# A change to a kernel

A Trainium2 kernel in raw Bass. Each change is traced through the code before it is run; then its result is given, and at the end why.

## The inputs

The reference program's inputs, by name, type and shape:

~~~text
x: float32 [4, 512, 288]
cond_1152: float32 [4, 288]
L0_cond_P: float32 [288, 64]
L0_cond_W: float32 [2016, 288]
L0_cond_b: float32 [2016]
L1_cond_W_qkv: float32 [288, 864]
L1_cond_b_qkv: float32 [864]
L1_cond_W_proj: float32 [288, 288]
L1_cond_b_proj: float32 [288]
L1_cond_W_fc1: float32 [288, 1152]
L1_cond_b_fc1: float32 [1152]
L1_cond_W_fc2: float32 [1152, 288]
L1_cond_b_fc2: float32 [288]
L1_cond_W_ada: float32 [288, 1728]
L1_cond_b_ada: float32 [1728]
L2_cond_w_qkv: float32 [288, 864]
L2_cond_b_qkv: float32 [864]
L2_cond_w_proj: float32 [288, 288]
L2_cond_b_proj: float32 [288]
L2_cond_qn_g: float32 [18]
L2_cond_qn_b: float32 [18]
L2_cond_kn_g: float32 [18]
L2_cond_kn_b: float32 [18]
L2_cond_w1: float32 [288, 1152]
L2_cond_b1: float32 [1152]
L2_cond_w2: float32 [1152, 288]
L2_cond_b2: float32 [288]
L2_cond_w_ada: float32 [288, 1728]
L2_cond_b_ada: float32 [1728]
L3_cond_w_adaln: float32 [288, 1728]
L3_cond_b_adaln: float32 [1728]
L3_cond_w_qkv: float32 [288, 864]
L3_cond_b_qkv: float32 [864]
L3_cond_w_proj: float32 [288, 288]
L3_cond_b_proj: float32 [288]
L3_cond_w_gate: float32 [288, 4]
L3_cond_w1: float32 [4, 288, 1152]
L3_cond_b1: float32 [4, 1152]
L3_cond_w2: float32 [4, 1152, 288]
L3_cond_b2: float32 [4, 288]
~~~

## The kernel

This version passes the check below. Parts that the changes do not touch are left out, as marked.

~~~python
from contextlib import ExitStack
import numpy as np
import concourse.bass as bass
from concourse import mybir
F32 = mybir.dt.float32
F32R = mybir.dt.float32r
ALU = mybir.AluOpType
ACT = mybir.ActivationFunctionType
AX = mybir.AxisListType.X
B, N, C = 4, 512, 288
H, HD = 16, 18
FF = 4 * C
D = 64
LAYERS = 3
EXPERTS = (1, 1, 4)
TT = N // 128
FT = FF // 128
NM = 3
MROWS = (126, 126, 36)
SCALE = float(HD) ** -0.5
LN_EPS, QK_EPS = 1e-6, 1e-5
VW = HD + 1
PAIRS = [(j, 7 + j) for j in range(7)] + [(14, 15)]
ORDER = [h for pair in PAIRS for h in pair]
NP = len(PAIRS)
PASSES = ((0, 0), (1, 1), (0, 2), (1, 3), (2, 0), (3, 1), (4, 4))
KROWS = (128, 128, 128, 128, 96)
QR0, QR1, QR2, QROW = 0, HD, 2 * HD, 3 * HD
HALF = 64
PLACED = 16 * 12
STEPS = 4 * B
SQUARINGS, DEGREE = 14, 6
ROUNDS = DEGREE - 1 + SQUARINGS
EBASE = [sum(EXPERTS[:l]) for l in range(LAYERS + 1)]
BANK = ("ln", "q", "k", "v", "qtok", "ktok", "max", "proj")
PLAIN = (
    [(2, "ln", 1, 2), (4, "q", 1, 0), (5, "q", 1, 1), (6, "q", 1, 2), (7, "k", 1, 0)],
    [(0, "k", 1, 1), (3, "k", 1, 2), (4, "proj", -1, 0), (6, "proj", -1, 1)],
    [(0, "proj", -1, 2), (2, "proj", -1, 3), (4, "v", 1, 0), (6, "v", 1, 1)] + [(4 + t, "stats", 2, t) for t in range(TT)],
    [(0, "v", 1, 2), (0, "mean", 2, 0), (2, "v", 1, 3), (2, "scale", 2, 0), (3, "scale", 2, 1), (4, "ln", 2, 0),
     (6, "ln", 2, 1)])
NORMED = (
# ... lines 43 to 50 left out
def query_unit(i):
    return i // 8, 1 - i % 2, i % 8 // 2
def key_unit(u):
    return u % 4 // 2, u % 2, u // 4
def plan(layer, s):
    b, g = divmod(s, 4)
    out = [(1, "max", s + 1, 0)] if s + 1 < STEPS else []
    if s > 0:
        out += [(u, "out", s - 1, k) for k, u in enumerate((1, 2, 2, 3))]
    if s == STEPS - 2:
        out += [(2 * t, "stats2", 0, t) for t in range(TT)]
    if s == STEPS - 1:
        out += [(0, "mean2", 0, 0), (4, "scale2", 0, 0), (5, "scale2", 0, 1)]
    out += [(u, kind, b + d, k) for u, kind, d, k in (NORMED if layer == 1 else PLAIN)[g] if 0 <= b + d < B]
    return sorted(out, key=lambda x: x[0])
def prologue(layer):
    def norm(b):
        return [("stats", b, t) for t in range(TT)] + [("mean", b, 0), ("scale", b, 0), ("scale", b, 1)]
    out = (norm(0) if layer == 0 else []) + [("split", 0, 0)] + [("ln", 0, c) for c in range(3)] + [("zero", 0, 0)]
    if layer == 1:
        out += [(qk + kind, 0, t) for qk in "qk" for t in range(TT) for kind in ("tok", "var")]
    else:
        out += norm(1)
    out += [(qk, 0, i) for qk in "qk" for i in range(NM)] + [("v", 0, t) for t in range(TT)]
    return out + (norm(1) if layer == 1 else [])
def warm_up(layer):
    out = [(17, "max", 0, 0)] + [(2 + 2 * c, "ln", 1, c) for c in range(3 if layer == 1 else 2)]
    if layer == 1:
        at = 9
        for kind, t in [("q", t) for t in range(TT)] + [("k", 0), ("k", 1)]:
            out.append((at, kind + "tok", 1, t))
            at += 3
            if (kind, t) != ("k", 1):
                out.append((at, kind + "var", 1, t))
    return sorted(out, key=lambda x: x[0])
EPILOGUE = [("out", STEPS - 1, k) for k in range(4)] + [("proj", B - 1, t) for t in range(TT)]
def all_order(layer):
    seq = prologue(layer) + [x[1:] for x in warm_up(layer)]
    for s in range(STEPS):
        seq += [x[1:] for x in plan(layer, s)]
    return seq + EPILOGUE
def misc_order(layer):
    return [key for key in all_order(layer) if key[0] in BANK]
def norm_plan(layer, b, f):
    if f == 1 and EXPERTS[layer] > 1:
        return [("gate", b, 0)]
    if f >= 6 and b + 1 < B:
        return [("ln", b + 1, f - 6)]
    return []
def norm_order(layer):
    seq = [("ln", 0, c) for c in range(3)]
    for b in range(B):
        for f_ in range(FT):
            seq += norm_plan(layer, b, f_)
    return seq
def number(orders):
    out, n = [], 0
    for seq in orders:
        out.append({key: n + i for i, key in enumerate(seq)})
        n += len(seq)
    return out
def build(nc, a, out):
    with ExitStack() as ctx:
        def sb(name, shape, dt=F32, where=ctx):
            return where.enter_context(nc.sbuf_tensor(name, shape, dt))
        ps = ctx.enter_context(nc.psum_tensor("ps", [128, 8, 512], F32))
        gate_rows = nc.dram_tensor("gate_rows", (LAYERS, B, 2, C), F32).ap()
        X = sb("X", [128, B * TT, C])
        ident = sb("ident", [128, 128])
        ada = sb("ada", [128, LAYERS, 3, 4, B])
        stats = sb("stats", [128, TT, 6])
        mv = sb("mv", [128, TT, 2])
        var4 = sb("var4", [128, TT])
        rowt0 = sb("rowt0", [128, TT])
        rstd = sb("rstd", [128, TT])
        neghalf = sb("neghalf", [128, H])
        xn = sb("xn", [128, TT, C + 64])
        act32 = sb("act32", [128, 2, N])
        gbc = sb("gbc", [128, B, C])
        rowt = sb("rowt", [128, TT, C])
        p0 = ExitStack()
        Psb = sb("Psb", [128, 3, D], F32, p0)
        PTz = sb("PT", [128, C], F32, p0)
        PT = PTz[0:D, :]
# ... lines 135 to 139 left out
        WA = sb("WA", [128, LAYERS, 3, 6 * C], F32, p0)
# ... lines 141 to 144 left out
        T = Tz[0:D, :]
        GIz = sb("GI", [128, 2 * D], F32, p0)
        GI = GIz[0:D, :]
        below = sb("below", [D, D], F32, p0)
        RG = sb("RG", [D, 2, D], F32, p0)
        NB = sb("NB", [D, D], F32, p0)
        small = sb("small", [D, 2, 8], F32, p0)
        plushalf = sb("plushalf", [D, 1], F32, p0)
        RT = sb("RT", [D, D], F32, p0)
# ... lines 154 to 156 left out
        BB, EF = BBz[0:D], EFz[0:D]
        ident2 = sb("ident2", [128, D], F32, p0)
        XT = sb("XT", [128, 3, N], F32, p0)
        YTz = sb("YT", [128, B, N], F32, p0)
        YT = YTz[0:D]
# ... lines 162 to 166 left out
        pa = ExitStack()
        Q3 = sb("Q3", [128, 2, NP, N], F32R, pa)
        K3 = sb("K3", [128, 2, NP, N], F32R, pa)
        stage = sb("stage", [126, 2, 2, NM, N], F32R, pa)
        Pr = sb("Pr", [128, 2, 4, N], F32, pa)
        V = sb("V", [128, 2, TT, 320], F32, pa)
        HQ = sb("HQ", [128, 5, N], F32R, pa)
        WQ = sb("WQ", [128, 5, 3 * C], F32R, pa)
        mrow, onerow = HQ[96:100, 4, :], WQ[96:97, 4, 0:N]
        WP = sb("WP", [128, 4, C], F32, pa)
# ... lines 177 to 180 left out
        squares = sb("squares", [128, C], F32, pa)
        qkcol = sb("qkcol", [126, 2, NM, 2], F32, pa)
        vrow = sb("vrow", [128, C], F32, pa)
        prow = sb("prow", [128, C], F32, pa)
        negmax = sb("negmax", [128, 2, TT, 4], F32, pa)
        QN = sb("QN", [128, TT, C], F32, pa)
# ... lines 187 to 191 left out
        HM = sb("HM", [128, B, 5, N], F32R, pm)
# ... lines 193 to 196 left out
        G = sb("G", [128, 3, 2, N], F32R, pm)
# ... lines 198 to 208 left out
        def sem(name):
            return ctx.enter_context(nc.semaphore(name))
# ... lines 211 to 260 left out
        a_free = sem("a_free")
        b_full = sem("b_full")
        b_free = sem("b_free")
        av_done = sem("av_done")
# ... lines 265 to 268 left out
        mrow_in = sem("mrow_in")
        staged = sem("staged")
        qk_var = sem("qk_var")
        qk_sum = sem("qk_sum")
# ... lines 273 to 278 left out
        wg_in = sem("wg_in")
        wg_split = sem("wg_split")
        f_full = sem("f_full")
        f_free = sem("f_free")
        g_ready = sem("g_ready")
        g_used = sem("g_used")
        acc_full = sem("acc_full")
        acc_free = sem("acc_free")
        norm_full = sem("norm_full")
        norm_free = sem("norm_free")
        hm_ready = sem("hm_ready")
        logits = sem("logits")
        cw_exp = sem("cw_exp")
        phase_over = sem("phase_over")
        out_done = sem("out_done")
        qk_in = [sem(f"qk_in{j}") for j in range(NP)]
        ones_set = sem("ones_set")
        ones_in = sem("ones_in")
        MISC = number([misc_order(l) for l in range(LAYERS)])
        NORM = number([norm_order(l) for l in range(LAYERS)])
        held = []
        for l in range(LAYERS):
            held += [(l, "att", *k) for k in misc_order(l) if k[0] in ("ln", "q", "k")]
            held += [(l, "mlp", *k) for k in norm_order(l) if k[0] == "ln"]
        HELD = {k: i for i, k in enumerate(held)}
        def shared(l, key):
            first = [k for k in prologue(l) if k[0] in BANK]
            return 6 if tuple(key) in first and first.index(tuple(key)) % 2 else 7
        steps = [0]
        def step():
            steps[0] += 1
            return steps[0]
        pool_steps = [0]
        def pool_step():
            pool_steps[0] += 1
            return pool_steps[0]
        def phase_begin(eng, k):
            eng.wait_ge(phase_over, 5 * k)
        def phase_end(eng):
            eng.sem_inc(phase_over, 1)
        def parts(dst, c):
            if c < 2:
                return dst[:, c, :], dst[:, 2 + c, :], slice(0, 128)
            return dst[0:96, 4, :], dst[32:64, 4, :], slice(32, 64)
        def low_of(eng, kind, i, k, h):
            if kind == "ln":
                hi, lo, rows = parts(HQ, k)
                high = hi if k < 2 else HQ[32:64, 4, :]
                return eng.tensor_tensor(lo, act32[rows, h % 2, :], high.bitcast(F32), ALU.subtract)
            rows, qk = MROWS[k], "qk".index(kind)
            return eng.tensor_tensor(stage[0:rows, qk, 1, k, :], act32[0:rows, h % 2, :],
                                     stage[0:rows, qk, 0, k, :].bitcast(F32), ALU.subtract)
        def two_banks(l, key):
            first = [k for k in prologue(l) if k[0] in BANK]
            return key in first[1:] and all(k[0] in ("ln", "q", "k") for k in (key, first[first.index(key) - 1]))
        def low_engine(l, kind, i):
            return "vector" if l == 1 or (kind == "ln" and i == 0) else "pool"
        def bc3(ap, n):
            return ap.unsqueeze(1).broadcast_to([ap.shape[0], n, ap.shape[1]])
        block = ctx.enter_context(nc.Block())
        @block.sync
        def _(sp):
# ... lines 341 to 359 left out
            phase_end(sp)
            def load3(dst, src, landed):
                sp.dma_start(dst[:, 0:2, :], src[0:256, :].rearrange("(s p) n -> p s n", p=128)).then_inc(landed, 16)
                for r in range(3):
                    sp.dma_start(dst[32 * r:32 * r + 32, 2, :], src[256:C, :]).then_inc(landed, 16)
            def wide(src):
                return src.broadcast_to([128, C])
            for l in range(LAYERS):
                phase_begin(sp, 2 * l + 1)
                load3(RawQ, a["w_qkv"][l], wq_in)
                sp.dma_start(WP[:, :, :], a["w_proj"][l]).then_inc(wp_in, 16)
                sp.dma_start(qkcol[:, :, :, :], a["qkcol"][l]).then_inc(wp_in, 16)
                sp.dma_start(vrow[:, :], wide(a["vrow"][l:l + 1])).then_inc(wp_in, 16)
                sp.dma_start(prow[:, :], wide(a["prow"][l:l + 1])).then_inc(wp_in, 16)
                for i in range(2):
                    sp.dma_start(qkrow[:, i, :], wide(a["qkrow"][l, i:i + 1])).then_inc(wp_in, 16)
                for b in range(B):
                    sp.dma_start(gbc[:, b, :], wide(gate_rows[l, b, 0:1, :])).then_inc(gate_in, 16)
                sp.wait_ge(ones_set, l + 1)
                for half in range(2):
                    row = HALF * half + QROW
                    sp.dma_start(
                        K3[row:row + 1, :, :, :].rearrange("p z h n -> p (z h) n").bitcast(F32),
                        onerow.bitcast(F32).unsqueeze(1).broadcast_to([1, 2 * NP, N])).then_inc(ones_in, 16)
                def place(b, p, which=(0, 1)):
                    if b > 1:
                        sp.wait_ge(b_full, 16 * (STEPS * l + 4 * (b - 2) + p // 2 + 1))
                    for qk in which:
                        dst = (Q3, K3)[qk]
                        for half, h in enumerate(PAIRS[p]):
                            m, j = divmod(h, 7)
                            for r, part in ((QR0, 0), (QR1, 1 - qk), (QR2, qk)):
                                at = HALF * half + r
                                sp.dma_start(
                                    dst[at:at + HD, b % 2, p, :].bitcast(F32),
                                    stage[HD * j:HD * j + HD, qk, part, m, :].bitcast(F32)).then_inc(qk_in[p], 16)
                def place_max(s):
                    sp.wait_ge(misc_free, MISC[l]["max", s, 0] + 1)
                    for i in range(4):
                        row = HALF * (i % 2) + QROW
                        sp.dma_start(
                            Q3[row:row + 1, s // 4 % 2, 2 * (s % 4) + i // 2, :].bitcast(F32),
                            HQ[96 + i:97 + i, 4, :].bitcast(F32)).then_inc(mrow_in, 16)
                sp.wait_ge(staged, 6 * 4 * l + 3)
                for p in range(2):
                    place(0, p, (0,))
                sp.wait_ge(staged, 6 * (4 * l + 1))
                for p in range(2):
                    place(0, p, (1,))
                for p in range(2, NP):
                    place(0, p)
                place_max(0)
                for s in range(STEPS):
                    b, g = divmod(s, 4)
                    if g == 0 and b > 0:
                        place(b, 6)
                        place(b, 7)
                    if s + 1 < STEPS:
                        place_max(s + 1)
                    if b + 1 < B:
                        if g == 1:
                            sp.wait_ge(staged, 6 * (4 * l + b + 2))
                            place(b + 1, 0)
                            place(b + 1, 1)
                        if g == 2:
                            place(b + 1, 2)
                            place(b + 1, 3)
                        if g == 3:
                            place(b + 1, 4)
                            place(b + 1, 5)
                phase_end(sp)
                phase_begin(sp, 2 * l + 2)
                E = EXPERTS[l]
                for e in range(E):
                    for q in range(6):
                        n = 6 * (EBASE[l] + e) + q
                        if n >= 3:
                            sp.wait_ge(w_split, 2 * (n - 2))
                        if q < 2:
                            sp.dma_start(raw[:, n % 3, :], a[f"w1_{l}"][e, 128 * q:128 * q + 128, :]).then_inc(w_raw[n % 3], 16)
                        elif q == 2:
                            for r in range(3):
                                sp.dma_start(raw[32 * r:32 * r + 32, n % 3, :], a[f"w1_{l}"][e, 256:C, :]).then_inc(w_raw[n % 3], 16)
                        else:
                            k = 3 * (q - 3)
# ... lines 445 to 460 left out
        def wg_in_total(l):
            n = 0
            for k in range(l + 1):
                n += 1 + EXPERTS[k] + B + (4 if EXPERTS[k] > 1 else 0)
            return 16 * n
        def raw_total(n):
            return 16 * ((2, 2, 4)[n % 3] * (n // 6) + (1, 1, 3, 2, 2, 4)[n % 6])
        @block.gpsimd
        def _(pool):
# ... lines 470 to 488 left out
            def norm_root(i):
                pool.wait_ge(var_ready, i + 1)
                pool.tensor_scalar(var4[:, :], mv[:, :, 1], LN_EPS, None, ALU.add).then_inc(pool_done, 1)
                pool.wait_ge(pool_done, pool_step())
                pool.tensor_tensor(rstd[:, :], var4[:, :], neghalf[:, 0:TT], ALU.pow).then_inc(rstd_ready, 1)
                pool.wait_ge(rstd_ready, i + 1)
            def heads_of(qk):
                return rowt[:, :, :] if qk else QN[:, :, :]
            def per_head(x):
                return x.unsqueeze(2).broadcast_to([128, x.shape[1], HD])
            def center(qk, b, t):
                n = 2 * TT * b + TT * qk + t
                x = heads_of(qk)[:, t, :]
                pool.wait_ge(qk_sum, n + 1)
                pool.tensor_scalar(qstat[:, 1, t, :], qstat[:, 0, t, :], 1.0 / HD, None, ALU.mult).then_inc(pool_done, 1)
                pool.wait_ge(pool_done, pool_step())
                xh = x.rearrange("p (h e) -> p h e", e=HD)
                pool.tensor_tensor(xh, xh, per_head(qstat[:, 1, t, :]), ALU.subtract).then_inc(pool_done, 1)
                pool.wait_ge(pool_done, pool_step())
                if n > 0:
                    pool.wait_ge(qk_var, n)
                pool.tensor_tensor(squares[:, :], x, x, ALU.mult).then_inc(qk_sq, 1)
            def head_roots(qk, b, t):
                n = 2 * TT * b + TT * qk + t
                v, r = qstat[:, 2, t, :], qstat[:, 3, t, :]
                pool.wait_ge(qk_var, n + 1)
                pool.tensor_scalar(v, v, 1.0 / HD, QK_EPS, ALU.mult, ALU.add).then_inc(pool_done, 1)
                pool.wait_ge(pool_done, pool_step())
                if b == 0:
# ... lines 518 to 520 left out
                pool.wait_ge(pool_done, pool_step())
                x = heads_of(qk)[:, t, :].rearrange("p (h e) -> p h e", e=HD)
                pool.tensor_tensor(x, x, per_head(r), ALU.mult).then_inc(qn_ready, 1)
                pool.wait_ge(qn_ready, n + 1)
            for l in range(LAYERS):
# ... lines 526 to 531 left out
                for kind, b, k in all_order(l):
# ... lines 533 to 536 left out
                    if kind in ("ln", "q", "k") and low_engine(l, kind, b) == "pool":
                        pool.wait_ge(misc_free, MISC[l][kind, b, k] + 1)
                        low_of(pool, kind, b, k, HELD[l, "att", kind, b, k]).then_inc(act_split if kind == "ln" else staged, 1)
                        if kind == "ln":
                            pool.wait_ge(act_split, 3 * (4 * l + b) + k + 1)
                        else:
                            pool.wait_ge(staged, 6 * (4 * l + b) + 3 * "qk".index(kind) + k + 1)
                    if kind in ("qtok", "ktok") and b > 0:
                        center("qk".index(kind[0]), b, k)
# ... lines 546 to 563 left out
        def _(dve):
# ... lines 565 to 583 left out
            def reduce_gram(j):
                k, r, m = j % 2, small[:, j % 2, 0:1], small[:, j % 2, 2:3]
                row = ps[0:D, k, 0:2 * D]
                dve.wait_ge(bc_g, j + 1)
                dve.reciprocal(r, row[:, j:j + 1]).then_inc(dve_done, 1)
                dve.wait_ge(dve_done, step())
                dve.scalar_tensor_tensor(out=m, in0=GI[:, j:j + 1], scalar=r, in1=below[:, j:j + 1],
                                         op0=ALU.mult, op1=ALU.mult).then_inc(dve_done, 1)
                dve.wait_ge(dve_done, step())
                dve.scalar_tensor_tensor(out=GI[:, :], in0=row, scalar=m, in1=GI[:, :],
                                         op0=ALU.mult, op1=ALU.add).then_inc(gi_upd, 1)
                dve.tensor_copy(RG[:, k, :], row[:, 0:D]).then_inc(n2_ready, 1)
# ... lines 596 to 619 left out
            def skew_add():
                dve.wait_ge(skew_mm, 1)
                dve.tensor_tensor(Up[:, :, :], ps[0:D, 6, 0:B * D].rearrange("p (b j) -> p b j", b=B),
                                  bc3(bsk[:, :], B), ALU.add).then_inc(up_ready, 1)
            def skew_scale():
                dve.wait_ge(skew_t, 1)
                dve.wait_ge(up_ready, 1)
                dve.scalar_tensor_tensor(out=Up[:, :, :], in0=ps[0:D, 7, 0:B * D].rearrange("p (b j) -> p b j", b=B),
                                         scalar=-1.0, in1=Up[:, :, :], op0=ALU.mult, op1=ALU.add).then_inc(dve_done, 1)
                dve.wait_ge(dve_done, step())
                sc = 2.0 ** -SQUARINGS
                for i, x in enumerate((sc, -sc)):
                    dve.tensor_scalar(BB[:, i, :, :], Up[:, :, :], x, None, ALU.mult).then_inc(skew_done, 1)
                    dve.tensor_scalar(EF[:, 0, i, :, :], Up[:, :, :], x / DEGREE, None, ALU.mult).then_inc(skew_done, 1)
# ... lines 634 to 678 left out
            def norm_stats(b, t):
                dve.bn_stats(stats[:, t, :], X[:, TT * b + t, :]).then_inc(dve_done, 1)
                step()
            def norm_mean():
                dve.wait_ge(dve_done, steps[0])
                for t in range(TT):
                    dve.bn_aggr(mv[:, t, :], stats[:, t, :]).then_inc(dve_done, 1)
                    step()
                dve.wait_ge(dve_done, steps[0])
                dve.tensor_copy(rowt0[:, 0:TT], mv[:, :, 0]).then_inc(var_ready, 1)
            def norm_scale(i, b, tiles):
                dve.wait_ge(rstd_ready, i + 1)
                for t in tiles:
                    dve.tensor_scalar(xn[:, t, 0:C], X[:, TT * b + t, :], mv[:, t, 0:1], rstd[:, t:t + 1],
                                      ALU.subtract, ALU.mult).then_inc(dve_done, 1)
                    step()
                dve.wait_ge(dve_done, steps[0])
                for r in range(2):
                    dve.tensor_copy(xn[:, tiles[0]:tiles[-1] + 1, C + 32 * r:C + 32 * r + 32],
                                    xn[:, tiles[0]:tiles[-1] + 1, C - 32:C]).then_inc(xn_ready, 1)
            def norm(i, b, free):
                for t in range(TT):
                    norm_stats(b, t)
                norm_mean()
                free()
                norm_scale(i, b, (0, 1))
                norm_scale(i, b, (2, 3))
            def split_weights(dst, src, c):
                if c < 2:
                    dve.tensor_copy(dst[:, c, :], src[:, :]).then_inc(dve_done, 1)
                    dve.wait_ge(dve_done, step())
                    return dve.tensor_tensor(dst[:, 2 + c, :], src[:, :], dst[:, c, :].bitcast(F32), ALU.subtract)
                dve.tensor_copy(dst[0:96, 4, :], src[0:96, :]).then_inc(dve_done, 1)
                dve.wait_ge(dve_done, step())
                return dve.tensor_tensor(dst[64:96, 4, :], src[64:96, :], dst[64:96, 4, :].bitcast(F32), ALU.subtract)
            for l in range(LAYERS):
                M, W = MISC[l], NORM[l]
                phase_begin(dve, 2 * l + 1)
                def heads_of(qk):
                    return rowt[:, :, :] if qk else QN[:, :, :]
                def work(kind, i, k):
# ... lines 720 to 732 left out
                    if kind == "out":
# ... lines 734 to 738 left out
                        elif k == 1:
                            dve.wait_ge(o_out, STEPS * l + i + 1)
                            dve.reciprocal(rsum[:, :], oTok[:, :, HD]).then_inc(o_rec, 1)
                        elif k == 2:
                            dve.wait_ge(o_rec, STEPS * l + i + 1)
# ... lines 744 to 751 left out
                    if kind in ("qvar", "kvar"):
# ... lines 753 to 756 left out
                        if i == 0:
                            dve.wait_ge(qk_sum, v + 1)
                            dve.tensor_scalar(qstat[:, 1, k, :], qstat[:, 0, k, :], 1.0 / HD, None, ALU.mult).then_inc(dve_done, 1)
                            dve.wait_ge(dve_done, step())
                            dve.tensor_tensor(x, x, qstat[:, 1, k, :].unsqueeze(2).broadcast_to([128, H, HD]),
# ... lines 762 to 798 left out
                    if kind in ("ln", "q", "k"):
                        if low_engine(l, kind, i) == "vector":
                            dve.wait_ge(misc_free, n + 1)
                            low_of(dve, kind, i, k, HELD[l, "att", kind, i, k]).then_inc(act_split if kind == "ln" else staged, 1)
                        return
                    dve.wait_ge(misc_full, n + 1)
                    bank = ps[:, shared(l, (kind, i, k)), :]
                    if kind == "v":
# ... lines 807 to 811 left out
                        dve.tensor_tensor(
                            V[:, i % 2, k, 0:H * VW].rearrange("p (h e) -> p h e", e=VW)[:, :, 0:HD],
                            bank[:, 0:C].rearrange("p (h e) -> p h e", e=HD),
                            vrow[:, :].rearrange("p (h e) -> p h e", e=HD), ALU.add).then_inc(misc_free, 1)
                    elif kind == "proj":
                        x = ptmp[:, :]
# ... lines 818 to 824 left out
                    elif kind in ("qtok", "ktok"):
                        qk = "qk".index(kind[0])
                        t = heads_of(qk)[:, k, :]
                        if k == 0 and i > 0:
                            dve.wait_ge(misc_full, M["qk"[qk], i - 1, NM - 1] + 1)
                        dve.tensor_tensor(t, bank[:, 0:C], qkrow[:, qk, :], ALU.add).then_inc(misc_free, 1)
                        dve.wait_ge(misc_free, n + 1)
                        dve.tensor_reduce(qstat[:, 0, k, :], t.rearrange("p (h e) -> p h e", e=HD),
                                          AX, ALU.add).then_inc(qk_sum, 1)
                def negmax_unit(s, i):
                    n = 16 * (STEPS * l + s) + i
                    if i == 0 and s >= 2:
                        dve.wait_ge(misc_full, M["max", s - 2, 0] + 1)
                    dve.wait_ge(a_full, n + 1)
                    pair, half, t = query_unit(i)
                    h = 2 * pair + half
                    dve.tensor_reduce(negmax[:, s % 2, t, h:h + 1], ps[:, 3 + n % 3, :],
                                      AX, ALU.max, negate=True).then_inc(a_free, 1)
# ... lines 843 to 862 left out
                E = EXPERTS[l]
                def mlp_norm(b):
                    def free():
                        dve.wait_ge(norm_full, W["ln", b - 1, 2] + 1)
                    norm(8 * l + 4 + b, b, free)
# ... lines 868 to 892 left out
                def split_hidden(n):
                    dve.wait_ge(f_free, n + 1)
                    if n >= 3:
                        U, ft = divmod(n - 3, FT)
                        if ft < FT - 1:
                            dve.wait_ge(g_used, (FT - 1) * U + ft + 1)
                        else:
                            dve.wait_ge(acc_full, TT * (U + 1))
                    x, k = g32[:, n % 2, :], n % 3
                    dve.tensor_copy(G[:, k, 0, :], x).then_inc(g_ready, 1)
                    dve.wait_ge(g_ready, 2 * n + 1)
                    dve.tensor_tensor(G[:, k, 1, :], x, G[:, k, 0, :].bitcast(F32), ALU.subtract).then_inc(g_ready, 1)
# ... lines 905 to 935 left out
                    def w(i, j):
                        p = pairs.index((i, j))
                        return wins[:, :, p:p + 1]
# ... lines 939 to 961 left out
                def weigh(b):
                    dve.wait_ge(cw_exp, b + 1)
                    dve.tensor_tensor(tmp4[:, 1, :, :], tmp4[:, 1, :, :], chosen[:, :, :], ALU.mult).then_inc(dve_done, 1)
                    dve.wait_ge(dve_done, step())
                    dve.tensor_reduce(top[:, 0, :], tmp4[:, 1, :, :], AX, ALU.add).then_inc(dve_done, 1)
                    dve.wait_ge(dve_done, step())
                    dve.reciprocal(top[:, 1, :], top[:, 0, :]).then_inc(dve_done, 1)
                    dve.wait_ge(dve_done, step())
                    dve.tensor_tensor(cw[:, b, :, :], tmp4[:, 1, :, :],
                                      top[:, 1, :].unsqueeze(2).broadcast_to([128, TT, 4]), ALU.mult).then_inc(dve_done, 1)
                    dve.wait_ge(dve_done, step())
# ... lines 973 to 981 left out
                for v, (e, b) in enumerate(units):
                    U = B * EBASE[l] + v
                    for ft in range(FT):
                        if e == 0:
# ... lines 986 to 990 left out
                            if E > 1 and ft == 3:
                                weigh(b)
                        if v == len(units) - 1 and ft == 5 and l + 1 < LAYERS:
                            norm(8 * (l + 1), 0, lambda: dve.wait_ge(norm_full, W["ln", B - 1, 2] + 1))
                        split_hidden(FT * U + ft)
                        if ft == 1 and v > 0:
                            finish(U - 1, *units[v - 1])
                        if e + 1 < E and b > 0 and ft in (3, 6):
                            piece(e + 1, 2 * (b - 1) + (ft == 6))
                finish(B * EBASE[l] + len(units) - 1, *units[-1])
                phase_end(dve)
        @block.scalar
        def _(act):
            act.wait_ge(p_in, 96)
            act.activation(cexp[:, :, :], ccol[:, :, :], ACT.Exp, scale=-1.0).then_inc(silu_exp, 1)
            def xt_copy(b, c):
                n = 3 * b + c
                rows = 128 if c < 2 else 32
                act.wait_ge(xt_mm, n + 1)
                if b > 0:
                    act.wait_ge(y_mm, b)
                act.activation(XT[0:rows, c, :], ps[0:rows, 4, :], ACT.Copy).then_inc(xt_ev, 1)
            def y_copy(b):
                act.wait_ge(y_mm, b + 1)
                act.activation(YT[:, b, :], ps[0:D, 5, :], ACT.Copy).then_inc(y_ev, 1)
            def exp_copy(r):
                act.wait_ge(exp_mm, 2 * r + 2)
                k = 1.0 / (DEGREE - 1 - r) if r < DEGREE - 1 else 1.0
                act.activation(EF[:, (r + 1) % 2].rearrange("p x b j -> p (x b j)"), ps[0:D, 6, :],
                               ACT.Copy, scale=k).then_inc(exp_ev, 1)
# ... lines 1021 to 1037 left out
            def hold(where, l, key):
                h = HELD[(l, where, *key)]
                if h >= 2:
                    pl, pw, *pk = held[h - 2]
                    if pw == "mlp":
                        act.wait_ge(hm_ready, 3 * (4 * pl + pk[1]) + pk[2] + 1)
                    elif pk[0] == "ln":
                        act.wait_ge(act_split, 3 * (4 * pl + pk[1]) + pk[2] + 1)
                    else:
                        act.wait_ge(staged, 6 * (4 * pl + pk[1]) + 3 * "qk".index(pk[0]) + pk[2] + 1)
                return act32[:, h % 2, :]
            for l in range(LAYERS):
                M, W = MISC[l], NORM[l]
                phase_begin(act, 2 * l + 1)
                def work(kind, i, k):
# ... lines 1053 to 1057 left out
                        act.activation(mrow, ps[0:4, 7, :], ACT.Copy).then_inc(misc_free, 1)
                    elif kind == "ln":
                        act.wait_ge(misc_full, n + 1)
                        rows = 128 if k < 2 else 96
                        if k == 0 and i > 0:
                            act.wait_ge(misc_full, M["v", i - 1, TT - 1] + 1)
                        shift, scale = ada[0:rows, l, k, 0, i:i + 1], ada[0:rows, l, k, 1, i:i + 1]
                        dst = hold("att", l, (kind, i, k))
                        act.activation(dst[0:rows, :], ps[0:rows, shared(l, (kind, i, k)), :], ACT.Identity, bias=shift, scale=scale)
                        act.activation(parts(HQ, k)[0], ps[0:rows, shared(l, (kind, i, k)), :], ACT.Identity,
                                       bias=shift, scale=scale).then_inc(misc_free, 1)
                    elif kind in ("q", "k"):
                        act.wait_ge(misc_full, n + 1)
                        rows, qk = MROWS[k], "qk".index(kind)
                        if kind == "q" and k == 0 and i > 0:
                            for placed in qk_in:
                                act.wait_ge(placed, PLACED * (4 * l + i))
                        if kind == "q" and k == 0 and i == 0:
                            act.wait_ge(wp_in, 96 * (l + 1))
                        dst = hold("att", l, (kind, i, k))
                        bias, scale = qkcol[0:rows, qk, k, 1:2], qkcol[0:rows, qk, k, 0:1] if l == 1 else 1.0
                        act.activation(dst[0:rows, :], ps[0:rows, shared(l, (kind, i, k)), :], ACT.Identity, bias=bias, scale=scale)
                        act.activation(stage[0:rows, qk, 0, k, :], ps[0:rows, shared(l, (kind, i, k)), :], ACT.Identity,
                                       bias=bias, scale=scale).then_inc(misc_free, 1)
                def exp_unit(s, u):
                    n, v = 16 * (STEPS * l + s) + u, 4 * (STEPS * l + s) + u // 4
                    if n == 16 * STEPS * l:
                        act.wait_ge(wq_split, 3 * (l + 1))
                    act.wait_ge(b_full, n + 1)
                    if u % 4 == 0 and v >= 2:
                        act.wait_ge(av_done, v - 1)
                    act.activation(Pr[:, (u // 4) % 2, u % 4, :], ps[:, n % 3, :], ACT.Exp, scale=SCALE).then_inc(b_free, 1)
# ... lines 1090 to 1101 left out
                E = EXPERTS[l]
                gelu = ACT.Gelu if l == 1 else ACT.Gelu_apprx_tanh
                def take_norm(b, c):
                    rows = 128 if c < 2 else 96
                    act.wait_ge(norm_full, W["ln", b, c] + 1)
                    dst = hold("mlp", l, ("ln", b, c))
                    shift, scale = ada[0:rows, l, c, 2, b:b + 1], ada[0:rows, l, c, 3, b:b + 1]
                    act.activation(dst[0:rows, :], ps[0:rows, 7, :], ACT.Identity, bias=shift, scale=scale)
                    act.activation(parts(HM[:, b], c)[0], ps[0:rows, 7, :], ACT.Identity,
                                   bias=shift, scale=scale).then_inc(norm_free, 1)
# ... lines 1112 to 1114 left out
                for v in range(E * B):
                    e, b = divmod(v, B)
                    for ft in range(FT):
                        n = FT * (B * EBASE[l] + v) + ft
# ... lines 1119 to 1132 left out
        def _(pe):
            mm = pe.matmul
            KD = (128, 128, 32)
# ... lines 1136 to 1141 left out
            def spread_gram(j):
                pe.wait_ge(gi_upd, j + 1)
                if j >= 2:
                    pe.wait_ge(n2_ready, j - 1)
                k = j % 2
                mm(ps[0:D, k, 0:2 * D], ident[:, j:j + 1].broadcast_to([128, D]), GIz[:, :],
                   start=True, stop=True).then_inc(bc_g, 1)
            def spread_top(j):
                if j > 0:
                    pe.wait_ge(t_upd, j)
                k = j % 2
                mm(ps[0:D, 2 + k, 0:D], ident[:, j:j + 1].broadcast_to([128, D]), Tz[:, :],
                   start=True, stop=True).then_inc(bc_t, 1)
            def x_transpose(b, c):
                n = 3 * b + c
                pe.wait_ge(x_in, 16 * B)
                if n > 0:
                    pe.wait_ge(xt_ev, n)
                for t in range(TT):
                    ins = pe.transpose(ps[0:KD[c], 4, 128 * t:128 * t + 128], X[:, TT * b + t, 128 * c:128 * c + KD[c]],
                                       ident[:, :])
                ins.then_inc(xt_mm, 1)
            def y_product(b):
                pe.wait_ge(xt_ev, 3 * b + 3)
                if b > 0:
                    pe.wait_ge(y_ev, b)
                for c in range(3):
                    ins = mm(ps[0:D, 5, :], Psb[0:KD[c], c, :], XT[0:KD[c], c, :], start=c == 0, stop=c == 2)
                ins.then_inc(y_mm, 1)
            def skew_columns(j0, j1):
                pe.wait_ge(w_in, 32)
                pe.wait_ge(silu_done, 1)
                pe.wait_ge(skew_zero, 1)
                o = ps[0:D, 6, 0:B * D].rearrange("p (b j) -> p b j", b=B)
                for j in range(j0, j1):
                    at = j * (j - 1) // 2
                    for c in range(3):
                        ins = mm(o[0:j, :, j], Wsk[0:KD[c], c, at:at + j], csil[0:KD[c], c, :], start=c == 0, stop=c == 2)
                if j1 == D:
                    ins.then_inc(skew_mm, 1)
            def skew_transpose():
                pe.wait_ge(up_ready, 1)
                for b in range(B):
                    ins = pe.transpose(ps[0:D, 7, D * b:D * b + D], Up[:, b, :], ident[0:D, 0:D])
                ins.then_inc(skew_t, 1)
# ... lines 1187 to 1261 left out
            def seven(o, lhs, rhs):
                for p in range(7):
                    w, h = PASSES[p]
                    ins = mm(o, lhs(w, h, KROWS[w]), rhs(w, h, KROWS[w]), start=p == 0, stop=p == 6)
                return ins
            for l in range(LAYERS):
                M, W = MISC[l], NORM[l]
                phase_begin(pe, 2 * l + 1)
                def work(kind, i, k):
# ... lines 1271 to 1279 left out
                    elif kind in ("q", "k") and l == 1:
# ... lines 1281 to 1283 left out
                        for t in range(TT):
                            ins = pe.transpose(bank[0:MROWS[k], 128 * t:128 * t + 128], src[:, t, 126 * k:126 * k + MROWS[k]],
                                               ident[:, :])
                    elif kind in ("q", "k"):
                        pe.wait_ge(act_split, 3 * (4 * l + i) + 3)
                        pe.wait_ge(wq_split, 3 * (l + 1))
                        at = C * "qk".index(kind) + 126 * k
                        ins = seven(bank[0:MROWS[k], :], lambda w, h, r: WQ[0:r, w, at:at + MROWS[k]],
                                    lambda w, h, r: HQ[0:r, h, :])
                    elif kind in ("v", "qtok", "ktok"):
# ... lines 1294 to 1298 left out
                    elif kind == "max":
                        pe.wait_ge(a_free, 16 * (STEPS * l + i + 1))
                        for t in range(TT):
                            ins = pe.transpose(bank[0:4, 128 * t:128 * t + 128], negmax[:, i % 2, t, :], ident[:, :])
                    elif kind == "proj":
                        pe.wait_ge(wp_in, 96 * (l + 1))
                        pe.wait_ge(ot_ready, STEPS * l + 4 * i + 4)
                        for g in range(4):
                            ins = mm(bank[:, 0:C], oT[:, (4 * i + g) % 5, 128 * k:128 * k + 128], WP[:, g, :],
                                     start=g == 0, stop=g == 3)
                    ins.then_inc(misc_full, 1)
                def query_scores(s, i):
                    n = 16 * (STEPS * l + s) + i
                    pair, half, t = query_unit(i)
                    p, z, at = 2 * (s % 4) + pair, s // 4 % 2, HALF * half
                    if i % 8 == 0:
                        pe.wait_ge(qk_in[p], PLACED * (4 * l + s // 4 + 1))
                    if n >= 3:
                        pe.wait_ge(a_free, n - 2)
                    mm(ps[:, 3 + n % 3, :], Q3[at:at + QROW, z, p, 128 * t:128 * t + 128], K3[at:at + QROW, z, p, :],
                       start=True, stop=True).then_inc(a_full, 1)
                def key_scores(s, u):
                    n = 16 * (STEPS * l + s) + u
                    if u == 0:
                        pe.wait_ge(mrow_in, 64 * (STEPS * l + s + 1))
                        if s == 0:
                            pe.wait_ge(ones_in, 32 * (l + 1))
                    if n >= 3:
                        pe.wait_ge(b_free, n - 2)
                    pair, half, t = key_unit(u)
                    p, z, at = 2 * (s % 4) + pair, s // 4 % 2, HALF * half
                    mm(ps[:, n % 3, :], K3[at:at + QROW + 1, z, p, 128 * t:128 * t + 128], Q3[at:at + QROW + 1, z, p, :],
                       start=True, stop=True).then_inc(b_full, 1)
                def values(s, t):
                    n = STEPS * l + s
                    pe.wait_ge(b_free, 16 * n + 4 * t + 4)
                    if t == 0:
                        pe.wait_ge(misc_free, M["v", s // 4, TT - 1] + 1)
                        if n > 0:
                            pe.wait_ge(o_out, n)
                    for i in range(4):
                        at = VW * (4 * (s % 4) + i)
                        ins = mm(ps[32 * i:32 * i + 32, 6, :], V[:, s // 4 % 2, t, at:at + 32], Pr[:, t % 2, i, :],
                                 start=t == 0, stop=t == TT - 1)
                    ins.then_inc(av_done, 1)
# ... lines 1344 to 1370 left out
                E = EXPERTS[l]
# ... lines 1372 to 1387 left out
                def hidden(e, b, ft):
                    n, k = FT * (B * (EBASE[l] + e) + b) + ft, (EBASE[l] + e) % 2
                    if ft == 0:
                        pe.wait_ge(hm_ready, 3 * (4 * l + b) + 3)
                        pe.wait_ge(w_split, 12 * (EBASE[l] + e) + 6)
                    if n >= 3:
                        pe.wait_ge(f_free, n - 2)
                    seven(ps[:, 4 + n % 3, :], lambda w, h, r: W1[0:r, k, w, 128 * ft:128 * ft + 128],
                          lambda w, h, r: HM[0:r, b, h, :]).then_inc(f_full, 1)
                def back(e, b, ft):
# ... lines 1398 to 1402 left out
                    for t in range(TT):
                        if ft == 0 and U > 0:
                            pe.wait_ge(acc_free, TT * (U - 1) + t + 1)
                        for p, (x, w) in enumerate(((0, 0), (1, 0), (0, 1))):
                            ins = mm(ps[:, t, 0:C], G[:, n % 3, x, 128 * t:128 * t + 128], W2[:, k, w, ft, :],
                                     start=ft == 0 and p == 0, stop=ft == FT - 1 and p == 2)
# ... lines 1409 to 1414 left out
                tiles = [(e, b, ft) for e in range(E) for b in range(B) for ft in range(FT)]
                for v, (e, b, ft) in enumerate(tiles):
                    if e == 0:
                        for key in norm_plan(l, b, ft):
# ... lines 1419 to 1425 left out
BACKGROUND = sorted(
# ... lines 1427 to 1431 left out
_INS = (["x", "P", "PT", "Wsk", "bsk", "cond", "ada_bcol", "ada_brow", "ada_w", "w_qkv", "w_proj", "qkcol", "vrow",
         "prow", "qkrow", "w_gate"] + [f"{n}_{l}" for l in range(LAYERS) for n in ("w1", "b1", "w2", "b2")])
def layout(inputs):
    g = {k: np.asarray(v) for k, v in inputs.items()}
    L = (dict(ada="L1_cond_W_ada", ba="L1_cond_b_ada", wq="L1_cond_W_qkv", bq="L1_cond_b_qkv", wp="L1_cond_W_proj",
# ... lines 1437 to 1462 left out
    for l in range(LAYERS):
# ... lines 1464 to 1479 left out
        for qk in range(2):
            for m in range(NM):
                r = MROWS[m]
                if l == 1:
                    o["qkcol"][l, :r, qk, m, 0] = np.tile(g["L2_cond_qn_g" if qk == 0 else "L2_cond_kn_g"], r // HD)
                    o["qkcol"][l, :r, qk, m, 1] = np.tile(g["L2_cond_qn_b" if qk == 0 else "L2_cond_kn_b"], r // HD)
# ... lines 1486 to 1488 left out
        E = EXPERTS[l]
# ... lines 1490 to 1495 left out
def kernel(**inputs):
    import concourse.bacc as bacc
    from concourse.bass_utils import run_bass_kernel_spmd
    nc = bacc.Bacc("TRN2", target_bir_lowering=False, num_devices=1)
    data = layout(inputs)
    arrays = {f"in_{k}": data[k] for k in _INS}
    aps = {k: nc.dram_tensor(f"in_{k}", data[k].shape, F32, kind="ExternalInput").ap() for k in _INS}
    result = nc.dram_tensor("out_0", (B, N, C), F32, kind="ExternalOutput").ap()
    build(nc, aps, result)
    r = run_bass_kernel_spmd(nc, [arrays], core_ids=[0])
    return r.results[0]["out_0"]
~~~

## The check

Each version is built for the chip and then run in the instruction-level simulator with its race detector on. The run must end, and the outputs must be finite and agree with the reference within bounds. A version can fail by a data race, a semaphore race, a deadlock, NaN or inf, wrong values, a read of memory that it has not written, or a refusal by the build. The simulator fills memory that was never written with NaN and refuses most reads of bytes that still belong to an earlier tile.

## Change 1, to the kernel above

~~~diff
--- before.py
+++ after.py
@@ -20,9 +20,8 @@
 SCALE = float(HD) ** -0.5
 LN_EPS, QK_EPS = 1e-6, 1e-5
 VW = HD + 1
-PAIRS = [(j, 7 + j) for j in range(7)] + [(14, 15)]
-ORDER = [h for pair in PAIRS for h in pair]
-NP = len(PAIRS)
+NP = H // 2
+ORDER = [h for p in range(NP) for h in (p, NP + p)]
 PASSES = ((0, 0), (1, 1), (0, 2), (1, 3), (2, 0), (3, 1), (4, 4))
 KROWS = (128, 128, 128, 128, 96)
 QR0, QR1, QR2, QROW = 0, HD, 2 * HD, 3 * HD
@@ -115,6 +114,7 @@
             return where.enter_context(nc.sbuf_tensor(name, shape, dt))
         ps = ctx.enter_context(nc.psum_tensor("ps", [128, 8, 512], F32))
         gate_rows = nc.dram_tensor("gate_rows", (LAYERS, B, 2, C), F32).ap()
+        heads_t = nc.dram_tensor("heads_t", (B, 2, 2, H, HD, N), F32).ap()
         X = sb("X", [128, B * TT, C])
         ident = sb("ident", [128, 128])
         ada = sb("ada", [128, LAYERS, 3, 4, B])
@@ -291,7 +291,8 @@
         cw_exp = sem("cw_exp")
         phase_over = sem("phase_over")
         out_done = sem("out_done")
-        qk_in = [sem(f"qk_in{j}") for j in range(NP)]
+        qk_in = [sem(f"qk_in{g}") for g in range(2)]
+        heads_out = sem("heads_out")
         ones_set = sem("ones_set")
         ones_in = sem("ones_in")
         MISC = number([misc_order(l) for l in range(LAYERS)])
@@ -381,18 +382,24 @@
                     sp.dma_start(
                         K3[row:row + 1, :, :, :].rearrange("p z h n -> p (z h) n").bitcast(F32),
                         onerow.bitcast(F32).unsqueeze(1).broadcast_to([1, 2 * NP, N])).then_inc(ones_in, 16)
-                def place(b, p, which=(0, 1)):
+                def spill(b, qk, m):
+                    sp.wait_ge(staged, 6 * (4 * l + b) + 3 * qk + m + 1)
+                    n = MROWS[m] // HD
+                    for part in range(2):
+                        sp.dma_start(heads_t[b, qk, part, 7 * m:7 * m + n].rearrange("h d n -> (h d) n"),
+                                     stage[0:MROWS[m], qk, part, m, :].bitcast(F32)).then_inc(heads_out, 16)
+                def place(b, qk, g):
+                    sp.wait_ge(heads_out, 16 * (12 * (4 * l + b) + 6 * qk + 6))
                     if b > 1:
-                        sp.wait_ge(b_full, 16 * (STEPS * l + 4 * (b - 2) + p // 2 + 1))
-                    for qk in which:
-                        dst = (Q3, K3)[qk]
-                        for half, h in enumerate(PAIRS[p]):
-                            m, j = divmod(h, 7)
-                            for r, part in ((QR0, 0), (QR1, 1 - qk), (QR2, qk)):
-                                at = HALF * half + r
-                                sp.dma_start(
-                                    dst[at:at + HD, b % 2, p, :].bitcast(F32),
-                                    stage[HD * j:HD * j + HD, qk, part, m, :].bitcast(F32)).then_inc(qk_in[p], 16)
+                        sp.wait_ge(b_full, 16 * (STEPS * l + 4 * (b - 2) + 2 * g + 2))
+                    dst = (Q3, K3)[qk]
+                    for half in range(2):
+                        h = NP * half + 4 * g
+                        for r, part in ((QR0, 0), (QR1, 1 - qk), (QR2, qk)):
+                            at = HALF * half + r
+                            sp.dma_start(
+                                dst[at:at + HD, b % 2, 4 * g:4 * g + 4, :].bitcast(F32),
+                                heads_t[b, qk, part, h:h + 4].rearrange("h d n -> d h n")).then_inc(qk_in[g], 16)
                 def place_max(s):
                     sp.wait_ge(misc_free, MISC[l]["max", s, 0] + 1)
                     for i in range(4):
@@ -400,33 +407,30 @@
                         sp.dma_start(
                             Q3[row:row + 1, s // 4 % 2, 2 * (s % 4) + i // 2, :].bitcast(F32),
                             HQ[96 + i:97 + i, 4, :].bitcast(F32)).then_inc(mrow_in, 16)
-                sp.wait_ge(staged, 6 * 4 * l + 3)
-                for p in range(2):
-                    place(0, p, (0,))
-                sp.wait_ge(staged, 6 * (4 * l + 1))
-                for p in range(2):
-                    place(0, p, (1,))
-                for p in range(2, NP):
-                    place(0, p)
+                for qk in range(2):
+                    for m in range(NM):
+                        spill(0, qk, m)
+                    if qk == 1:
+                        place(0, 0, 0)
+                place(0, 1, 0)
+                place(0, 0, 1)
+                place(0, 1, 1)
                 place_max(0)
                 for s in range(STEPS):
                     b, g = divmod(s, 4)
-                    if g == 0 and b > 0:
-                        place(b, 6)
-                        place(b, 7)
                     if s + 1 < STEPS:
                         place_max(s + 1)
                     if b + 1 < B:
                         if g == 1:
-                            sp.wait_ge(staged, 6 * (4 * l + b + 2))
-                            place(b + 1, 0)
-                            place(b + 1, 1)
+                            for qk in range(2):
+                                for m in range(NM):
+                                    spill(b + 1, qk, m)
                         if g == 2:
-                            place(b + 1, 2)
-                            place(b + 1, 3)
+                            place(b + 1, 0, 0)
+                            place(b + 1, 1, 0)
                         if g == 3:
-                            place(b + 1, 4)
-                            place(b + 1, 5)
+                            place(b + 1, 0, 1)
+                            place(b + 1, 1, 1)
                 phase_end(sp)
                 phase_begin(sp, 2 * l + 2)
                 E = EXPERTS[l]
@@ -1070,8 +1074,7 @@
                         act.wait_ge(misc_full, n + 1)
                         rows, qk = MROWS[k], "qk".index(kind)
                         if kind == "q" and k == 0 and i > 0:
-                            for placed in qk_in:
-                                act.wait_ge(placed, PLACED * (4 * l + i))
+                            act.wait_ge(heads_out, 16 * 12 * (4 * l + i))
                         if kind == "q" and k == 0 and i == 0:
                             act.wait_ge(wp_in, 96 * (l + 1))
                         dst = hold("att", l, (kind, i, k))
@@ -1311,8 +1314,8 @@
                     n = 16 * (STEPS * l + s) + i
                     pair, half, t = query_unit(i)
                     p, z, at = 2 * (s % 4) + pair, s // 4 % 2, HALF * half
-                    if i % 8 == 0:
-                        pe.wait_ge(qk_in[p], PLACED * (4 * l + s // 4 + 1))
+                    if i == 0 and s % 2 == 0:
+                        pe.wait_ge(qk_in[s % 4 // 2], PLACED * (4 * l + s // 4 + 1))
                     if n >= 3:
                         pe.wait_ge(a_free, n - 2)
                     mm(ps[:, 3 + n % 3, :], Q3[at:at + QROW, z, p, 128 * t:128 * t + 128], K3[at:at + QROW, z, p, :],
~~~

### Trace

1. Diff, in order.
- `PAIRS` is gone, `NP = H // 2` = 8, and `ORDER` becomes 0, 8, 1, 9, and so on.
- New DRAM tensor `heads_t` (4, 2, 2, 16, 18, 512).
- `qk_in` shrinks to two semaphores; `heads_out` is new.
- `place(b, p, which)` becomes `spill(b, qk, m)` (stage to `heads_t`) and `place(b, qk, g)` (`heads_t` to Q3 or K3).
- SP prologue and step loop are reordered.
- ACT's wait before reusing `stage` moves from `qk_in` to `heads_out`.
- PE waits on `qk_in[s % 4 // 2]` at even steps.

2. Pairing. Pair p now holds heads p and 8+p. `place` with half 0 uses `h = 4g`, with half 1 `h = 8 + 4g`; destination pairs 4g..4g+3 receive h..h+3. g=0: pairs 0-3 get heads 0-3 and 8-11; g=1: pairs 4-7 get 4-7 and 12-15. This agrees with `ORDER`. V and WP order depends on `layout`, which is partly left out.

3. Shapes and bounds. `spill` m=0 writes heads 0..6, 126 rows; m=1 heads 7..13, 126 rows; m=2 has n = 36//18 = 2, heads 14 and 15. All 16 heads are written for both parts. The source `stage[0:MROWS[m], ...]` was produced in full. `place` moves [18, 4, 512] from "d h n" into partitions `at` to `at+17`; the highest is 64+36+17 = 117. Partitions are dim 0 only, and the last dim is contiguous. Part 0 is the high value, part 1 the low one, so QR1 takes part 1 for Q and 0 for K as before. These operands are legal.

4. Who writes `stage` before the spill? ACT writes the high part and increments `misc_free`; the low engine waits for it, subtracts, and increments `staged`. `spill(b, qk, m)` waits for `6 * (4 * l + b) + 3 * qk + m + 1`: for l=0, b=0 these are 1..6; for b=3, 19..24. One low engine handles q and k in a layer, in that order, so each value names one write. Closed.

5. Can ACT overwrite `stage` under a spill? Each batch issues 2·3·2 = 12 spill DMAs, 192 increments. `act.wait_ge(heads_out, 16 * 12 * (4 * l + i))` for l=0, i=1 is 192, the full total issued by then: spills of batch 1 need batch 1's `staged`, which needs this ACT wait. Exact. For i=3 it is 576, again the full total. Layer changes pass through `phase_over` after PE has used every placed tile.

6. `qk_in` counts. Each `place` issues 2·3 = 6 DMAs; both qk give 12, or 192 = `PLACED`. Could batch 1's increments meet batch 0's wait? `place(1, 0, 0)` is issued at s=2, after `place_max(3)`, whose max needs query scores of steps 0..3, so PE has passed both batch 0 waits. At s=3 `place_max(4)` needs step 4 scores, which need `qk_in[0]` ≥ 384, filled by the places issued at s=2. No cycle. `place(1, *, 1)` then feeds step 6, whose max is wanted at s=5. Closed.

7. Overwriting Q3 and K3. For b=2, g=0 the wait is `b_full` ≥ 16·2 = 32, covering steps 0 and 1, which read pairs 0-3 of z=0; g=1 waits for 64. The query matmuls of those steps were issued before, and the Trainium skill (TensorE page) states that MATMULs complete in program order. Row 54 belongs to `place_max` and row 54 of K3 to ones; `place` writes rows 0..53 of each half. Disjoint.

8. Does `heads_out` order `heads_t` writes before the `place` reads? The wait is `16 * (12 * (4 * l + b) + 6 * qk + 6)`. For l=0, b=0, qk=0 it is 96, meant to be the six q spills. The prologue loop runs qk=0: three spills (6 DMAs), nothing else; qk=1: three more spills (6 DMAs); then `if qk == 1: place(0, 0, 0)`. So when SP reaches the wait for 96, twelve DMAs with 192 possible increments have been issued.

9. Could something between the groups prove the q spills done? `spill(0, 1, m)` waits only for `staged` 4, 5, 6. Those come from ACT and the low engine on the k half of `stage`; for i=0 ACT has no wait on `heads_out`. SP has no wait on `heads_out` before 96 either. So 80 increments from q spills plus 16 from a k spill can meet 96 while one q spill has not landed. Are same-queue DMAs ordered? The Trainium skill on DMA engines says completion is not FIFO per issuing engine, and that with DMAs in flight sharing one semaphore a wait can pass on a later DMA's increments. Also k differs here: 126 rows divide by 14 engines, 36 rows by 12, so the remaining 16 − k increments are written at once. The suspicion stands.

10. Step loop, same question. At s=1 `spill(1, 0..1, 0..2)` issues 12 DMAs, taking the total from 192 to 384. At s=2 `place(1, 0, 0)` waits for 16·18 = 288, with the k spills already issued. `place_max(2)` precedes the spills and `place_max(3)` waits only for `misc_free`. Thus 288 is again an intermediate value that different increments can meet. s=6 and s=10 repeat it. The qk=1 waits (192, 384) are full totals and are exact.

11. Weighing. Pairing, counts, stage reuse, tile reuse and progress close. The fault met first is the layer 0 wait of `heads_out` ≥ 96 in `place(0, 0, 0)`, an ambiguous count existing on every schedule of the program; whether the read of `heads_t` behind it is stale depends on timing. The forecast is a semaphore race, with some doubt over how the detector treats DMAs on one queue.

Verdict before the run: it fails with a semaphore race (chance of passing: 24 in 100).

### Result

The version failed with a semaphore race.

~~~text
SemaphoreRace: SP (I-117) waits for semaphore $189 heads_out >= 96, which can be met by SP (I-99) (incremented it to 16), SP (I-100) (incremented it to 32), SP (I-102) (incremented it to 48), SP (I-103) (incremented it to 64), SP (I-105) (incremented it to 80), SP (I-106) (incremented it to 96) and also by SP (I-108) (incremented it to 112), SP (I-109) (incremented it to 128), SP (I-111) (incremented it to 144), SP (I-112) (incremented it to 160), SP (I-114) (incremented it to 176), SP (I-115) (incremented it to 192): on hardware the wait may pass after either.
~~~

## Trying a fix

Steps 8 to 10 found it: the q wait `heads_out >= 96` in `place` can be met by SP (I-108) to (I-115), the k spills, and steps 2, 6 and 10 repeat it. A repair needs separate q and k counts; splitting the semaphore keeps the spill order.

~~~diff
--- before.py
+++ after.py
@@ -293,5 +293,5 @@
         out_done = sem("out_done")
         qk_in = [sem(f"qk_in{g}") for g in range(2)]
-        heads_out = sem("heads_out")
+        heads_out = [sem(f"heads_out{qk}") for qk in range(2)]
         ones_set = sem("ones_set")
         ones_in = sem("ones_in")
@@ -388,7 +388,7 @@
                     for part in range(2):
                         sp.dma_start(heads_t[b, qk, part, 7 * m:7 * m + n].rearrange("h d n -> (h d) n"),
-                                     stage[0:MROWS[m], qk, part, m, :].bitcast(F32)).then_inc(heads_out, 16)
+                                     stage[0:MROWS[m], qk, part, m, :].bitcast(F32)).then_inc(heads_out[qk], 16)
                 def place(b, qk, g):
-                    sp.wait_ge(heads_out, 16 * (12 * (4 * l + b) + 6 * qk + 6))
+                    sp.wait_ge(heads_out[qk], 16 * 6 * (4 * l + b + 1))
                     if b > 1:
                         sp.wait_ge(b_full, 16 * (STEPS * l + 4 * (b - 2) + 2 * g + 2))
@@ -1075,5 +1075,6 @@
                         rows, qk = MROWS[k], "qk".index(kind)
                         if kind == "q" and k == 0 and i > 0:
-                            act.wait_ge(heads_out, 16 * 12 * (4 * l + i))
+                            for spilled in heads_out:
+                                act.wait_ge(spilled, 16 * 6 * (4 * l + i))
                         if kind == "q" and k == 0 and i == 0:
                             act.wait_ge(wp_in, 96 * (l + 1))
~~~

Each batch adds 6 DMAs, 96 counts, to each semaphore, and the next batch's spills come after SP's waits and after ACT's two waits. Every awaited value is therefore a full total. One semaphore is added, yet `qk_in` and `heads_out` together use four where the passing kernel used eight. What remains is a second fault behind the first, likeliest in left-out lines of `layout` that use the head order. Chance of passing: 86 in 100.

The patched version deadlocked.

~~~text
DeadlockException: Deadlock detected!
simulate(): machine quiescent with 10 timeline(s) still parked — deadlock:
  Core 0: PE waits for SP, SP waits for ACT, ACT waits for PE.
  Core 0: PE is stuck at I-13717 (EventSemaphore, just before kernel.py:1322): qk_in0 (Sem187) is 192 and must be >= 384. SP I-183 (DMACopy, kernel.py:400) would add 16, but comes 4 instructions after I-178, where SP is stuck; 131 more instructions would add to it.
  Core 0: SP is stuck at I-178 (DMACopy, kernel.py:407): misc_free (Sem149) is 25 and must be >= 26. ACT I-9047 (Activation, kernel.py:1062) would add 1, but comes 2 instructions after I-9044, where ACT is stuck; 258 more instructions would add to it.
[cut]
~~~

### A second try, on top of the first

The `heads_out` race is gone; a deadlock that it hid shows. `qk_in0` at 192 lacks batch 1, so PE stands before step 4's first query scores. `place(1, 0, 0)` would supply it, but at s=2 it follows `place_max(3)`, where SP wants `misc_free` 26: layer 0 numbers `max` 3 as 25. PE likely issues step 4's first query scores before that transpose; its order is left out, and the message's account of ACT's wait is cut. Step 6 of the trace missed this. The change set it off by moving the first places from `g == 1` to `g == 2`. Both g=0 places must precede `place_max(3)`, and likewise `place_max(7)` and `place_max(11)`; the end of `g == 1`, after the spills, serves.

~~~diff
--- before.py
+++ after.py
@@ -426,5 +426,4 @@
                                 for m in range(NM):
                                     spill(b + 1, qk, m)
-                        if g == 2:
                             place(b + 1, 0, 0)
                             place(b + 1, 1, 0)
~~~

At s=1 the places follow `place_max(2)`, whose scores come after PE's batch 0 waits, so `qk_in` counts stay exact. Batch 2 waits for `b_full` 32 at s=5, already reachable. The g=1 places at s=3 follow only `place_max(4)`, and step 6's query scores likely begin in step 4, as the old order of pairs 4 to 7 suggests. What remains is a fault in the values, should left-out lines of `layout` fix the old head order. Chance of passing: 85 in 100.

The patched version passed the check.

The run confirms both patches together: no fault is left that the check sees. It was not run on a chip. This is a cure: each `heads_out[qk]` wait asks for a full total. Given up is the change's `g == 2` slot: the g=0 places now go ahead of `place_max(3)`. The second try's "likely" order of PE guessed at left-out lines; the pass agrees with it without proving it. The first patch without the second deadlocked; the second was not run without the first. The first try is wrong that a repair needs separate q and k counts: on one semaphore, the q and k waits could both ask for the total up to the end of the batch, 12 DMAs a batch. In the second try, `place(1, 0, 0)` supplies only 96 of the missing 192 counts, and `place(1, 1, 0)` the rest.

## Why change 1 failed

The deciding rule is in the message and in the Trainium skill on DMA engines: completion is not FIFO per issuing engine, and a shared semaphore can be filled by a later DMA's increments. Before the change the q and k rows did not pass through DRAM on their way to Q3 and K3: `place` copied straight from `stage`, behind `staged`, which the compute engines raise.

The second rule is one of progress. SP is one program: a wait in `place_max` holds back every DMA behind it, so it must not come before the DMAs that the awaited `max` depends on through PE's order. Before the change, pairs 0 and 1 of the next batch were placed at `g == 1`, ahead of that wait. The move of these places is therefore part of the repair.

A chip can be harmed by the first fault: `place` may read q rows of `heads_t` that have not landed. No chip run shows it (not run).

The trace in hindsight. The forecast of a semaphore race was right. Steps 8 and 9 decided it, and the message confirms them. Step 10's second place, the wait for 288 after 384 may have been issued, is ambiguous by the same arithmetic, though in the changed version SP would stop in `place_max(3)` ahead of it; in the patched version it is `heads_out[0]` at 192, a full total.

Step 6 is false where it says "No cycle": it asked what `place_max(4)` needs, but not whether PE stands before step 4's scores while `place_max(3)` is still awaited. The first try's run deadlocked there, so step 11's "progress close" is false too. The first try's forecast looked for a hidden fault in `layout`; it lay in SP's order.

The doubt in step 11 about DMAs on one queue is settled: the detector does not take SP's issue order as completion order. Step 2 left the head order in V and WP to `layout`, partly left out; the patched version keeps the new pairing and meets the bounds.

To carry over. When DMAs of two groups are counted on one semaphore, compare each wait with the total that may already be issued when it runs: a wait for the first group's share is unsafe if the second group can be in flight, even from the same queue, unless the second group's increments are ordered after the first group's. When a DMA is moved behind another wait of its queue, check that nothing this wait depends on needs that DMA, other engines' work issued ahead included.
